# A change to a kernel

A Trainium2 kernel in raw Bass. Each change is traced through the code before it is run; then its result is given, and at the end why.

## The inputs

From the reference program:

~~~python
kernel_name = 'mk_seq_postln_d1_jaxref_r8_f57cc1'
~~~

The reference program's inputs, by name, type and shape:

~~~text
L0_attn_hidden_states: float32 [2, 512, 512]
L0_attn_up_w: float32 [128, 512]
L0_attn_gate_w: float32 [128, 512]
L0_attn_local_point: float32 [128]
L0_attn_local_approx_output: float32 [512, 128]
L0_attn_fuse_weight: float32 [512, 128, 6]
L0_attn_discount_factor: float32 [6]
L0_attn_ffn_gate_w: float32 [1248, 512]
L0_attn_ffn_up_w: float32 [1248, 512]
L0_attn_ffn_down_w: float32 [512, 1248]
L0_ffn_w1: float32 [1376, 512]
L0_ffn_w2: float32 [1376, 512]
L0_ffn_w3: float32 [512, 1376]
~~~

## The kernel

This version passes the check below. Lines that stand in the diff are not repeated here, as marked.

~~~python
from contextlib import ExitStack
import numpy as np
import concourse.bass as bass
from concourse import mybir
F32 = mybir.dt.float32
F32R = mybir.dt.float32r
BF16 = mybir.dt.bfloat16
ALU = mybir.AluOpType
ACT = mybir.ActivationFunctionType
AX_X = mybir.AxisListType.X
P = 128
TOK = 1024
D = 512
DC = D // P
HALF = 512
TT = TOK // P
S = 128
G = 6
F1 = 1248
F2 = 1376
C1 = -(-F1 // P)
C2 = -(-F2 // P)
KEEP_FROM = 5
THD = 2.5
EPS = 1e-5
BLOCK = 64
TINY = 1.1754943508222875e-38
CODE = np.array([-1.0, -0.6961928009986877, -0.5250730514526367, -0.39491748809814453, -0.28444138169288635,
                 -0.18477343022823334, -0.09105003625154495, 0.0, 0.07958029955625534, 0.16093020141124725,
                 0.24611230194568634, 0.33791524171829224, 0.44070982933044434, 0.5626170039176941,
                 0.7229568362236023, 1.0], dtype=np.float32)
BOUND = (CODE[:-1] + CODE[1:]) * np.float32(0.5)
NB = len(BOUND)
STEEP = 2.0 ** 60
def code_rises():
    rises = []
    for k in range(NB):
        r = np.float32(CODE[k + 1] - CODE[k])
        near = (r, np.nextafter(r, np.float32(2)), np.nextafter(r, np.float32(0)))
        rises.append(float([x for x in near if np.float32(CODE[k] + x) == CODE[k + 1]][0]))
    return rises
# ... lines 42 to 60 stand in the diff
        nonlocal done
# ... lines 62 to 95 stand in the diff
            return ctx.enter_context(nc.sbuf_tensor(name, shape, dt))
        def sem(name):
            return ctx.enter_context(nc.semaphore(name))
        x_hi, x_lo = sb("x_hi", [P, DC, TOK], F32R), sb("x_lo", [P, DC, TOK], F32R)
        R = sb("R", [P, TT, D])
        h = sb("h", [P, C2 * TOK])
        w_hi, w_lo = sb("w_hi", [P, 2, 1024], F32R), sb("w_lo", [P, 2, 1024], F32R)
        l_hi, l_lo = sb("l_hi", [P, 2, TOK], F32R), sb("l_lo", [P, 2, TOK], F32R)
        w3T = sb("w3T", [P, C2 * D])
        Q = sb("Q", [P, C2, UW])
        acc = sb("acc", [P, 2, UW])
        NR = 3
        relu = sb("relu", [P, NR, UW], BF16)
        amax, rcp = sb("amax", [P, UNITS, UW // BLOCK]), sb("rcp", [P, UNITS, UW // BLOCK])
        ident = sb("ident", [P, P])
        point_sb, disc, fact = sb("point_sb", [P, 1]), sb("disc", [P, G]), sb("fact", [P, G])
        stats, mv = sb("stats", [P, TT, 6]), sb("mv", [P, TT, 2])
        std = sb("std", [P, 5, TT])
        PS = ctx.enter_context(nc.psum_tensor("PS", [P, 8, 512], F32))
        xT_raw = h[:, 0:DC * TOK].rearrange("p (c t) -> p c t", c=DC)
        up, delta, ta, tb, kept = (h[:, (DC + i) * TOK:(DC + i + 1) * TOK] for i in range(5))
        term_tile = [up, ta, tb, ta, tb, ta, tb]
        def w_raw(j):
            return w3T[:, (j % RAW_SLOTS) * 1024:(j % RAW_SLOTS) * 1024 + 1024]
        def job_shape(j):
            kind, f = JOBS[j]
            if kind in ("pre",):
                return P, 2 * DC * P
            if kind == "fuse":
# ... lines 125 to 133 stand in the diff
        s_R = sem("s_R")
        s_raw = [sem(f"s_raw{i}") for i in range(RAW_SLOTS)]
        s_q = [sem(f"s_q{i}") for i in range(C2)]
        s_out = sem("s_out")
        s_fact = sem("s_fact")
        s_xh, s_xl = sem("s_xh"), sem("s_xl")
        s_whi = sem("s_whi")
        s_wlo = sem("s_wlo")
        s_wlo4 = sem("s_wlo4")
# ... lines 143 to 148 stand in the diff
        s_keep = sem("s_keep")
        s_pair = sem("s_pair")
        s_silu = sem("s_silu")
        s_h = sem("s_h")
        s_l_used = sem("s_l_used")
        s_tile = sem("s_tile")
        s_y = sem("s_y")
        s_st, s_ln, s_sqrt, s_norm = sem("s_st"), sem("s_ln"), sem("s_sqrt"), sem("s_norm")
        s_xtr = sem("s_xtr")
        s_prep = sem("s_prep")
        s_nrm = sem("s_nrm")
        s_relu = sem("s_relu")
        s_step = sem("s_step")
        s_dq = sem("s_dq")
        s_tr = sem("s_tr")
        s_w3tr = sem("s_w3tr")
# ... lines 165 to 175 stand in the diff
            kind, f = JOBS[j - 2]
            if kind == "pre":
                eng.wait_ge(s_pre, 1)
            elif kind in ("in", "nf4in"):
                eng.wait_ge(s_pair, 2 * (f + 1) + (2 * C1 if kind == "nf4in" else 0))
            else:
# ... lines 182 to 194 stand in the diff
                kind, f = JOBS[j]
                if j >= RAW_SLOTS:
                    sp.wait_ge(s_wlo, j - RAW_SLOTS + 1)
                p, n = job_shape(j)
                src = {"pre": lambda: w_pre, "fuse": lambda: w_fuse[f], "in": lambda: w_in[:, f * 1024:f * 1024 + n],
# ... lines 200 to 215 stand in the diff
                load_job(j)
            sp.dma_start(R[:], xN).then_inc(s_R, 16)
            sp.dma_start(ident[:], ident_in).then_inc(s_ident, 16)
            for u in range(2, C2):
                load_unit(u)
            for j in range(RAW_SLOTS, RAW_JOBS):
# ... lines 222 to 229 stand in the diff
            sp.wait_ge(s_out, 16 * TT)
        @block.scalar
        def _(act):
            def copy(dst, src, **kw):
                return nc.scalar.activation(dst, src, ACT.Copy, **kw)
            def step_functions(key):
# ... lines 236 to 247 stand in the diff
                act.wait_ge(s_raw[j % RAW_SLOTS], 16 * (j // RAW_SLOTS + 1))
                wait_w_slot(act, j)
# ... lines 250 to 256 stand in the diff
            def silu(i, layer):
                f, half, g = i // 2, i % 2, i + (layer - 1) * 2 * C1
                p, bank = rows(f, F1 if layer == 1 else F2), 2 * ((i + 1) % 3)
                act.wait_ge(s_pair, g + 1)
                if layer == 2 and i == 0:
# ... lines 262 to 274 stand in the diff
                act.wait_ge(s_t, m + 1)
                if m >= 2:
                    wait_stage2(act, m - 2)
                scale = {} if m == 0 else {"scale": fact[:, m - 1:m]}
                copy(l_hi[:, m % 2, :], term_tile[m], **scale).then_inc(s_lhi, 1)
                step_functions(("term", m))
            split_raw(JOB["in", 0])
            for i in range(2 * C1):
                if i % 2 == 0 and i // 2 + 1 < C1:
                    split_raw(JOB["in", i // 2 + 1])
                step_functions(("pair", 1, i))
                silu(i, 1)
            for f in range(C1):
# ... lines 288 to 294 stand in the diff
                j, m = JOB["nf4in", f], rows(f, F2)
                act.wait_ge(s_tr, f + 1)
                wait_w_slot(act, j)
                copy(w_hi[:, j % 2, 0:2 * DC * m].rearrange("p (c m) -> p c m", m=m),
                     PS[:, 6:8, :].rearrange("p b (c m) -> p (b c) m", m=P)[:, :, 0:m]).then_inc(s_whi, 1)
            split_nf4(0)
            for t in range(TT):
                act.wait_ge(s_xtr, t + 1)
                copy(x_hi[:, :, t * P:(t + 1) * P],
                     PS[:, t % 6, :].rearrange("p (c t) -> p c t", c=DC)).then_inc(s_xh, 1)
            for i in range(2 * C2):
                step_functions(("pair", 2, i))
                silu(i, 2)
# ... lines 308 to 327 stand in the diff
                                     ACT.Sqrt).then_inc(s_sqrt, 1)
        @block.vector
        def _(dve):
            v = nc.vector
            small = [0]
            def link(ins):
                small[0] += 1
# ... lines 335 to 364 stand in the diff
                        v.scalar_tensor_tensor(sum_, step, RISE[k], sum_, ALU.min, ALU.add).then_inc(s_step, 1)
            def gate_times_up(i, layer):
                f, half, g = i // 2, i % 2, i + (layer - 1) * 2 * C1
                p, bank = rows(f, F1 if layer == 1 else F2), 2 * ((i + 1) % 3)
                hv = h[0:p, f * TOK + half * HALF:f * TOK + (half + 1) * HALF]
                dve.wait_ge(s_silu, g + 1)
                v.tensor_tensor(hv, PS[0:p, bank + 1, :], hv, ALU.mult).then_inc(s_h, 1)
            def add_tiles(n0, tiles):
# ... lines 373 to 382 stand in the diff
                for t in tiles:
                    dve.wait_ge(s_st, small[0])
                    ins = v.bn_aggr(mv[:, t, :], stats[:, t, :])
                    ins.then_inc(s_st, 1)
                small[0] += len(tiles)
                dve.wait_ge(s_st, small[0])
                var, root, inv, tmp, tmp2 = (std[:, r, a:b] for r in range(5))
                v.tensor_scalar(var, mv[:, a:b, 1], EPS, None, ALU.add).then_inc(s_ln, 1)
                dve.wait_ge(s_sqrt, sq)
                link(v.reciprocal(inv, root))
                link(v.tensor_tensor(tmp, inv, inv, ALU.mult))
                link(v.tensor_tensor(tmp2, tmp, var, ALU.mult))
                link(v.tensor_scalar(tmp, tmp2, -0.5, 1.5, ALU.mult, ALU.add))
                link(v.tensor_tensor(tmp2, inv, tmp, ALU.mult))
                for t in tiles:
                    v.tensor_scalar(R[:, t, :], R[:, t, :], mv[:, t, 0:1], std[:, 4, t:t + 1], ALU.subtract,
                                    ALU.mult).then_inc(s_norm, 1)
            for c in range(DC):
# ... lines 401 to 406 stand in the diff
            v.tensor_scalar(delta, PS[:, 2:4, :].rearrange("p b n -> p (b n)"), point_sb[:, 0:1], None,
                            ALU.subtract).then_inc(s_pre_read, 1)
            dve.wait_ge(s_pre_read, 1)
            v.scalar_tensor_tensor(kept, delta, THD, delta, ALU.is_le, ALU.mult).then_inc(s_keep, 1)
            dve.wait_ge(s_keep, 1)
            v.scalar_tensor_tensor(kept, delta, -THD, kept, ALU.is_ge, ALU.mult).then_inc(s_keep, 1)
            for m in range(G + 1):
                if m < G:
                    dve.wait_ge(s_t, m + 1)
                    if m >= 2:
                        dve.wait_ge(s_lhi, m)
                    if m + 1 == KEEP_FROM:
                        dve.wait_ge(s_keep, 2)
                    v.tensor_tensor(term_tile[m + 1], term_tile[m], kept if m + 1 == KEEP_FROM else delta,
                                    ALU.mult).then_inc(s_t, 1)
                dve.wait_ge(s_lhi, m + 1)
                if m == 1:
                    dve.wait_ge(s_fact, 1)
                if m >= 2:
                    wait_stage2(dve, m - 2)
                scale = 1.0 if m == 0 else fact[:, m - 1:m]
                v.scalar_tensor_tensor(l_lo[:, m % 2, :], term_tile[m], scale, l_hi[:, m % 2, :].bitcast(F32),
                                       ALU.mult, ALU.subtract).then_inc(s_llo_t, 1)
                add_steps(("term", m))
            dve.wait_ge(s_R, 16)
            add_tiles(0, range(TT))
            for i in range(2 * C1):
                add_steps(("pair", 1, i))
# ... lines 435 to 444 stand in the diff
                wait_w_slot(dve, j)
                n = 2 * DC * m
                v.tensor_tensor(w_lo[:, j % 2, 0:n].rearrange("p (c m) -> p c m", m=m),
                                PS[:, 6:8, :].rearrange("p b (c m) -> p (b c) m", m=P)[:, :, 0:m],
                                w_hi[:, j % 2, 0:n].bitcast(F32).rearrange("p (c m) -> p c m", m=m),
                                ALU.subtract).then_inc(s_wlo4, 1)
            lo_nf4(0)
            for t in range(TT):
                dve.wait_ge(s_xh, DC + t + 1)
                v.tensor_tensor(x_lo[:, :, t * P:(t + 1) * P],
                                PS[:, t % 6, :].rearrange("p (c t) -> p c t", c=DC),
                                x_hi[:, :, t * P:(t + 1) * P].bitcast(F32), ALU.subtract).then_inc(s_xl, 1)
            for i in range(2 * C2):
                add_steps(("pair", 2, i))
# ... lines 459 to 470 stand in the diff
            def scale_units(key):
# ... lines 472 to 488 stand in the diff
                wait_w_slot(pool, j)
# ... lines 490 to 502 stand in the diff
            lo_raw(JOB["in", 0])
            for i in range(2 * C1):
                if i % 2 == 0 and i // 2 + 1 < C1:
                    lo_raw(JOB["in", i // 2 + 1])
                scale_units(("pair", 1, i))
            for f in range(C1):
# ... lines 509 to 533 stand in the diff
                    pe.wait_ge(s_wlo4, JOBS[j][1] + 1)
                else:
                    pe.wait_ge(s_wlo, lo_jobs_raw(j))
            def project(j, kind, half, bank, m):
                wh = w_hi[:, j % 2, 0:2 * DC * m].rearrange("p (g c m) -> p g c m", g=2, c=DC)
                wl = w_lo[:, j % 2, 0:2 * DC * m].rearrange("p (g c m) -> p g c m", g=2, c=DC)
                for c in range(DC):
                    xs = slice(half * HALF, (half + 1) * HALF)
                    last = product(PS[0:m, bank, :], wh[:, kind, c, :], wl[:, kind, c, :], x_hi[:, c, xs],
                                   x_lo[:, c, xs], c == 0, c == DC - 1)
                return last
            def pair(i, layer, job):
                f, half, m = i // 2, i % 2, rows(i // 2, F1 if layer == 1 else F2)
                bank = 2 * ((i + 1) % 3)
                if half == 0:
                    wait_job(job)
                if i >= 3:
                    pe.wait_ge(s_h, i - 2 + (layer - 1) * 2 * C1)
                elif layer == 1:
                    pe.wait_ge(s_y, bank + 2)
                else:
                    pe.wait_ge(s_xl, DC + (4 if i == 0 else TT))
                project(job, 0, half, bank, m)
                last = project(job, 1, half, bank + 1, m)
# ... lines 558 to 582 stand in the diff
                    for c in range(DC):
                        last = t_.transpose(PS[:, 6 + g_, c * P:c * P + m],
                                            Q[0:m, f, g_ * D + c * P:g_ * D + (c + 1) * P], ident[0:m, 0:m])
                last.then_inc(s_tr, 1)
            wait_job(0)
            wh0 = w_hi[:, 0, :].rearrange("p (g c m) -> p g c m", g=2, c=DC)
            wl0 = w_lo[:, 0, :].rearrange("p (g c m) -> p g c m", g=2, c=DC)
            for c in range(DC):
                pe.wait_ge(s_xh, c + 1)
                pe.wait_ge(s_xl, c + 1)
                for kind in range(2):
                    for half in range(2):
                        xs = slice(half * HALF, (half + 1) * HALF)
                        last = product(PS[:, 2 * kind + half, :], wh0[:, kind, c, :], wl0[:, kind, c, :],
                                       x_hi[:, c, xs], x_lo[:, c, xs], c == 0, c == DC - 1)
            last.then_inc(s_pre, 1)
            pe.wait_ge(s_pre_read, 1)
            for m in range(G + 1):
                stage2(("fuse", m), m == 0, m == G)
            for i in range(2 * C1):
                pair(i, 1, JOB["in", i // 2])
            pe.wait_ge(s_h, 2 * C1)
            for f in range(C1):
                stage2(("out", f), f == 0, f == C1 - 1)
            pe.wait_ge(s_ident, 16)
            pe.wait_ge(s_y, 2 * TT)
            transpose_nf4(0)
            for t in range(TT):
                pe.wait_ge(s_norm, t + 1)
                if t >= 6:
                    pe.wait_ge(s_xl, DC + t - 5)
                for c in range(DC):
                    last = t_.transpose(PS[:, t % 6, c * P:(c + 1) * P], R[:, t, c * P:(c + 1) * P], ident[:])
                last.then_inc(s_xtr, 1)
            for i in range(2 * C2):
# ... lines 618 to 640 stand in the diff
    import concourse.bacc as bacc
    from concourse.bass_utils import run_bass_kernel_spmd
    def a(t):
        return np.asarray(t)
    def chunks_in(*ws):
        width = ws[0].shape[0]
        parts = []
        for f in range(-(-width // P)):
            m = min(P, width - f * P)
            both = np.stack([w[f * P:f * P + m].reshape(m, DC, P) for w in ws])
            parts.append(both.transpose(3, 0, 2, 1).reshape(P, 2 * DC * m))
        return np.ascontiguousarray(np.concatenate(parts, axis=1))
    x = a(L0_attn_hidden_states)
    x2 = x.reshape(TOK, D)
    fuse = a(L0_attn_fuse_weight)
    arrays = {
        "xT": np.ascontiguousarray(x2.T.reshape(DC, P, TOK).transpose(1, 0, 2)),
        "xN": np.ascontiguousarray(x2.reshape(TT, P, D).transpose(1, 0, 2)),
        "w_pre": chunks_in(a(L0_attn_up_w), a(L0_attn_gate_w)),
        "w_fuse": np.ascontiguousarray(np.stack([a(L0_attn_local_approx_output).T]
                                                + [fuse[:, :, g].T for g in range(G)])),
        "w_in": chunks_in(a(L0_attn_ffn_gate_w), a(L0_attn_ffn_up_w)),
        "w_out": np.ascontiguousarray(a(L0_attn_ffn_down_w).T),
        "point": a(L0_attn_local_point).reshape(S, 1),
        "discount": a(L0_attn_discount_factor).reshape(1, G),
        "w1": np.ascontiguousarray(a(L0_ffn_w1)),
        "w2": np.ascontiguousarray(a(L0_ffn_w2)),
        "w3": np.ascontiguousarray(a(L0_ffn_w3)).reshape(D // 2, PAIR),
        "ident_in": np.eye(P, dtype=np.float32),
    }
    nc = bacc.Bacc("TRN2", target_bir_lowering=False, num_devices=1)
    args = {name: nc.dram_tensor(name, v.shape, mybir.dt.from_np(v.dtype), kind="ExternalInput").ap()
            for name, v in arrays.items()}
    out = nc.dram_tensor("out", (TOK, D), F32, kind="ExternalOutput").ap()
    build(nc, **args, out=out)
    r = run_bass_kernel_spmd(nc, [arrays], core_ids=[0])
    return r.results[0]["out"].reshape(x.shape)
~~~

## The check

Each version is built for the chip and then run in the instruction-level simulator with its race detector on. The run must end, and the outputs must be finite and agree with the reference within bounds. A version can fail by a data race, a semaphore race, a deadlock, NaN or inf, wrong values, a read of memory that it has not written, or a refusal by the build. The simulator fills memory that was never written with NaN and refuses most reads of bytes that still belong to an earlier tile.

## Change 1, to the kernel above

~~~diff
--- before.py
+++ after.py
@@ -42,19 +42,25 @@
 RISE = code_rises()
 UW = 1024
 PAIR = 2 * F2
-W3_UNITS = [(q, a, min(UW, PAIR - a)) for q in range(2) for a in range(0, PAIR, UW)]
-UNITS = C2 + len(W3_UNITS)
-def unit_shape(u):
-    if u < C2:
-        return u, min(P, F2 - u * P), UW
-    q, a, width = W3_UNITS[u - C2]
-    return 3 * q + a // UW, P, width
+PAIR_BLOCKS = PAIR // BLOCK
+ROW_BLOCKS = PAIR_BLOCKS // 2
+W3_PARTS = 3
+NARROW = ROW_BLOCKS // W3_PARTS
+UNITS = C2 + 2 * W3_PARTS
+def unit_rows(u):
+    return min(P, F2 - u * P) if u < C2 else P
+def unit_width(u):
+    return UW if u < C2 or (u - C2) % W3_PARTS == 2 else 2 * NARROW * BLOCK
+def w3_unit_of(q, c):
+    return C2 + W3_PARTS * q + min(2, (2 * c + 2) // NARROW)
 STEPS = [(u, k) for _, u, k in sorted((NB * u + 1.8 * k, u, k) for u in range(UNITS) for k in range(NB))]
 FIRST = {u: STEPS.index((u, 0)) for u in range(UNITS)}
 LAST = {u: STEPS.index((u, NB - 1)) for u in range(UNITS)}
-PREP = {u: max(0, FIRST[u] - 8) for u in range(UNITS)}
+LEAD = 6
+PREP = {u: max(0, FIRST[u] - LEAD) for u in range(UNITS)}
 PREPS = {s: [u for u in range(UNITS) if PREP[u] == s] for s in range(len(STEPS))}
-TERM_STEPS, PAIR_STEPS, DOWN_STEPS, FFN_STEPS = 3, 4.25, 4, 5
+START_STEPS, TERM_STEPS, PAIR_STEPS, DOWN_STEPS, NORM_STEPS, FFN_STEPS, LAST_STEPS = 8, 3, 4.25, 4, 2, 4, 2.3
+AHEAD = 2
 def deal():
     done, plan = 0, {}
     def give(key, upto):
@@ -62,34 +68,46 @@
         upto = min(len(STEPS), max(done, int(upto)))
         plan[key] = (done, upto)
         done = upto
+    give("start", START_STEPS)
     for m in range(G + 1):
         give(("term", m), done + TERM_STEPS)
     base = done
     for i in range(2 * C1):
         give(("pair", 1, i), base + PAIR_STEPS * (i + 1))
+    base = done
     for f in range(C1):
-        give(("down", 1, f), done + DOWN_STEPS)
-    give(("norm", 1), max(done, LAST[0] + 1))
+        give(("down", 1, f), base + DOWN_STEPS * (f + 1))
+    give("norm", max(done + NORM_STEPS, LAST[0] + 1))
     base = done
     for i in range(2 * C2):
-        f = i // 2
-        need = LAST[min(f + 1, C2 - 1)] + 1 if i % 2 == 0 else 0
-        most = PREP[C2] if i < 3 else PREP[C2 + 3] if i < 9 else len(STEPS)
+        need = LAST[min(i // 2 + 1, C2 - 1)] + 1 if i % 2 == 0 else 0
+        most = PREP[C2] if i < 3 else PREP[C2 + W3_PARTS] if i < 9 else len(STEPS)
         give(("pair", 2, i), min(max(base + FFN_STEPS * (i + 1), need), most))
-    give(("w3", 0), LAST[C2 + 2] + 1)
-    give(("w3", 1), len(STEPS))
+    give("w3", LAST[w3_unit_of(0, AHEAD - 1)] + 1)
+    base = done
+    for n in range(2 * C2):
+        ahead = min(n + AHEAD, 2 * C2 - 1)
+        give(("down", 2, n), max(base + LAST_STEPS * (n + 1), LAST[w3_unit_of(ahead // C2, ahead % C2)] + 1))
+    assert done == len(STEPS)
     return plan
 PLAN = deal()
 JOBS = ([("pre", 0)] + [("fuse", m) for m in range(G + 1)] + [("in", f) for f in range(C1)]
-        + [("out", f) for f in range(C1)] + [("nf4in", f) for f in range(C2)] + [("nf4out", f) for f in range(C2)])
+        + [("out", f) for f in range(C1)] + [("nf4in", f) for f in range(C2)]
+        + [("nf4out", n) for n in range(2 * C2)])
 JOB = {job: j for j, job in enumerate(JOBS)}
 RAW_JOBS = 1 + (G + 1) + 2 * C1
 RAW_SLOTS = 5
 LHS = {("fuse", m): m for m in range(G + 1)}
 LHS.update({("out", f): G + 1 + f for f in range(C1)})
-LHS.update({("nf4out", f): G + 1 + C1 + f for f in range(C2)})
+LHS.update({("nf4out", n): G + 1 + C1 + n for n in range(2 * C2)})
+LASTS = [G, G + C1, G + C1 + C2, G + C1 + 2 * C2]
+ADD_FIRST = C2
+VECTOR_LO = C2 + 6
 def rows(f, width):
     return min(P, width - f * P)
+def job_rows(job):
+    kind, f = job
+    return P if kind == "fuse" else rows(f, F1) if kind == "out" else rows(f % C2, F2)
 def build(nc, xT, xN, w_pre, w_fuse, w_in, w_out, point, discount, w1, w2, w3, ident_in, out):
     with ExitStack() as ctx:
         def sb(name, shape, dt=F32):
@@ -125,9 +143,7 @@
                 return P, D
             if kind == "in":
                 return P, 2 * DC * rows(f, F1)
-            if kind == "nf4in":
-                return P, 2 * DC * rows(f, F2)
-            return rows(f, F1 if kind == "out" else F2), D
+            return rows(f, F1), D
         s_point = sem("s_point")
         s_ident = sem("s_ident")
         s_x = [sem(f"s_x{c}") for c in range(DC)]
@@ -143,6 +159,7 @@
         s_lhi = sem("s_lhi")
         s_llo_t = sem("s_llo_t")
         s_llo_h = sem("s_llo_h")
+        s_llo_v = sem("s_llo_v")
         s_pre = sem("s_pre")
         s_pre_read = sem("s_pre_read")
         s_t = sem("s_t")
@@ -165,11 +182,10 @@
         s_w3T = sem("s_w3T")
         block = ctx.enter_context(nc.Block())
         def wait_stage2(eng, n):
-            lasts = [G, G + C1, G + C1 + C2]
-            if n in lasts:
-                eng.wait_ge(s_tile, TT * (lasts.index(n) + 1))
+            if n in LASTS:
+                eng.wait_ge(s_tile, TT * (LASTS.index(n) + 1))
             else:
-                eng.wait_ge(s_l_used, n + 1 - sum(1 for x in lasts if x < n))
+                eng.wait_ge(s_l_used, n + 1 - sum(1 for x in LASTS if x < n))
         def wait_w_slot(eng, j):
             if j < 2:
                 return
@@ -182,13 +198,44 @@
                 wait_stage2(eng, LHS[JOBS[j - 2]])
         def lo_jobs_raw(j):
             return sum(1 for kind, _ in JOBS[:j + 1] if kind != "nf4in")
-        def quant_view(u):
-            slot, p, width = unit_shape(u)
-            return Q[0:p, slot, 0:width]
-        def scale_view(t, u):
-            _, p, width = unit_shape(u)
-            n = width // BLOCK
-            return t[0:p, u, 0:n].unsqueeze(2).broadcast_to([p, n, BLOCK])
+        def unit_count(u):
+            return sum(2 if x >= C2 and (x - C2) % W3_PARTS == 2 else 1 for x in range(u + 1))
+        def scaled(u):
+            return 3 * unit_count(u)
+        normalised = quantised = unit_count
+        def w3_tile(q):
+            return Q[:, W3_PARTS * q:W3_PARTS * (q + 1), :].rearrange("p a n -> p (a n)")
+        def unit_read(u):
+            if u < C2:
+                return Q[0:unit_rows(u), u, :]
+            q, a = divmod(u - C2, W3_PARTS)
+            row = ROW_BLOCKS * BLOCK
+            if a < 2:
+                return w3_tile(q)[:, 0:2 * row].rearrange("p (r n) -> p r n", r=2)[
+                    :, :, a * NARROW * BLOCK:(a + 1) * NARROW * BLOCK]
+            return w3_tile(q)[:, BLOCK:BLOCK + 2 * row].rearrange("p (r n) -> p r n", r=2)[
+                :, :, (2 * NARROW - 1) * BLOCK:]
+        def unit_parts(u):
+            p = unit_rows(u)
+            if u < C2:
+                return [(Q[0:p, u, :].rearrange("p (b e) -> p b e", e=BLOCK), 0, UW // BLOCK)]
+            q, a = divmod(u - C2, W3_PARTS)
+            if a < 2:
+                return [(unit_read(u).rearrange("p r (b e) -> p r b e", e=BLOCK), 0, 2 * NARROW)]
+            first = w3_tile(q)[:, 2 * NARROW * BLOCK:3 * NARROW * BLOCK]
+            second = w3_tile(q)[:, PAIR - (NARROW + 1) * BLOCK:PAIR]
+            return [(first.rearrange("p (b e) -> p b e", e=BLOCK), 0, NARROW),
+                    (second.rearrange("p (b e) -> p b e", e=BLOCK), NARROW + 1, NARROW + 1)]
+        def per_block(t, u, b, n):
+            v = t[0:unit_rows(u), u, b:b + n]
+            return v.rearrange("p (r b) -> p r b", r=2) if n == 2 * NARROW else v
+        def spread(t, u, b, n):
+            v, p = per_block(t, u, b, n), unit_rows(u)
+            if n == 2 * NARROW:
+                return v.unsqueeze(3).broadcast_to([p, 2, NARROW, BLOCK])
+            return v.unsqueeze(2).broadcast_to([p, n, BLOCK])
+        def out_bank(q, t):
+            return t // 2 if q == 0 else (4, 5, 0, 1)[t // 2]
         @block.sync
         def _(sp):
             def load_job(j):
@@ -200,16 +247,15 @@
                        "out": lambda: w_out[f * P:f * P + p, :]}[kind]()
                 sp.dma_start(w_raw(j)[0:p, 0:n], src).then_inc(s_raw[j % RAW_SLOTS], 16)
             def load_unit(u):
-                _, p, _ = unit_shape(u)
+                p = unit_rows(u)
                 sp.dma_start(Q[0:p, u, 0:D], w1[u * P:u * P + p, :]).then_inc(s_q[u], 16)
                 sp.dma_start(Q[0:p, u, D:2 * D], w2[u * P:u * P + p, :]).then_inc(s_q[u], 16)
             load_job(0)
             for c in range(DC):
                 sp.dma_start(xT_raw[:, c, :], xT[:, c, :]).then_inc(s_x[c], 16)
-                if c == 0:
-                    load_unit(0)
-                    sp.dma_start(point_sb[:], point).then_inc(s_point, 16)
-                    sp.dma_start(disc[:], discount.broadcast_to([P, G])).then_inc(s_point, 16)
+            sp.dma_start(point_sb[:], point).then_inc(s_point, 16)
+            sp.dma_start(disc[:], discount.broadcast_to([P, G])).then_inc(s_point, 16)
+            load_unit(0)
             load_job(1)
             load_unit(1)
             for j in range(2, RAW_SLOTS):
@@ -222,8 +268,7 @@
                 load_job(j)
             for q in range(2):
                 sp.wait_ge(s_tr, 3 * q + 3)
-                sp.dma_start(Q[:, 3 * q:3 * q + 3, :].rearrange("p a n -> p (a n)")[:, 0:PAIR],
-                             w3[q * P:(q + 1) * P, :]).then_inc(s_q[3 * q], 16)
+                sp.dma_start(w3_tile(q)[:, 0:PAIR], w3[q * P:(q + 1) * P, :]).then_inc(s_q[3 * q], 16)
             for t in range(TT):
                 sp.wait_ge(s_norm, TT + t + 1)
                 sp.dma_start(out[t * P:(t + 1) * P, :], R[:, t, :]).then_inc(s_out, 16)
@@ -236,12 +281,17 @@
                 a, b = PLAN[key]
                 for s in range(a, b):
                     u, k = STEPS[s]
-                    _, p, width = unit_shape(u)
+                    p, width = unit_rows(u), unit_width(u)
                     if k == 0:
-                        act.wait_ge(s_nrm, u + 1)
+                        act.wait_ge(s_nrm, normalised(u))
+                        if u >= C2 and (u - C2) % W3_PARTS == 2:
+                            act.wait_ge(s_dq, quantised(u - 2))
                     if s >= NR:
                         act.wait_ge(s_step, s - NR + 1)
-                    nc.scalar.activation(relu[0:p, s % NR, 0:width], quant_view(u), ACT.Relu, scale=STEEP,
+                    dst = relu[0:p, s % NR, 0:width]
+                    if u >= C2:
+                        dst = dst.rearrange("p (r n) -> p r n", r=2)
+                    nc.scalar.activation(dst, unit_read(u), ACT.Relu, scale=STEEP,
                                          bias=float(-BOUND[k]) * STEEP).then_inc(s_relu, 1)
             def split_raw(j):
                 p, n = job_shape(j)
@@ -250,7 +300,7 @@
                 copy(w_hi[0:p, j % 2, 0:n], w_raw(j)[0:p, 0:n]).then_inc(s_whi, 1)
             def split_h(job):
                 kind, f = job
-                p, n = rows(f, F1 if kind == "out" else F2), LHS[job]
+                f, p, n = f % C2, job_rows(job), LHS[job]
                 act.wait_ge(s_h, 2 * (f + 1) + (2 * C1 if kind == "nf4out" else 0))
                 wait_stage2(act, n - 2)
                 copy(l_hi[0:p, n % 2, :], h[0:p, f * TOK:(f + 1) * TOK]).then_inc(s_lhi, 1)
@@ -262,13 +312,14 @@
                     act.wait_ge(s_llo_h, C1)
                 nc.scalar.activation(h[0:p, f * TOK + half * HALF:f * TOK + (half + 1) * HALF], PS[0:p, bank, :],
                                      ACT.Silu).then_inc(s_silu, 1)
-            act.wait_ge(s_point, 32)
-            nc.scalar.activation(fact[:], disc[:], ACT.Exp, scale=-1.0).then_inc(s_fact, 1)
             for c in range(DC):
                 act.wait_ge(s_x[c], 16)
                 copy(x_hi[:, c, :], xT_raw[:, c, :]).then_inc(s_xh, 1)
                 if c == 0:
                     split_raw(0)
+            act.wait_ge(s_point, 32)
+            nc.scalar.activation(fact[:], disc[:], ACT.Exp, scale=-1.0).then_inc(s_fact, 1)
+            step_functions("start")
             act.wait_ge(s_fact, 1)
             for m in range(G + 1):
                 split_raw(JOB["fuse", m])
@@ -288,7 +339,7 @@
                 split_raw(JOB["out", f])
                 split_h(("out", f))
                 step_functions(("down", 1, f))
-            step_functions(("norm", 1))
+            step_functions("norm")
             act.wait_ge(s_ln, 1)
             nc.scalar.activation(std[:, 1, :], std[:, 0, :], ACT.Sqrt).then_inc(s_sqrt, 1)
             def split_nf4(f):
@@ -308,20 +359,25 @@
                 if i % 2 == 0 and i // 2 + 1 < C2:
                     split_nf4(i // 2 + 1)
             act.wait_ge(s_wlo, RAW_JOBS)
-            for q in range(2):
-                step_functions(("w3", q))
-                for c in range(C2):
-                    m, n = rows(c, F2), q * C2 + c
-                    act.wait_ge(s_w3tr, n + 1)
-                    dst = w3T[0:m, c * D + q * 2 * P:c * D + (q + 1) * 2 * P].rearrange("p (j r) -> p r j", r=2)
-                    copy(dst, PS[0:m, 6 + n % 2, 0:2 * P].rearrange("p (r j) -> p r j", r=2)).then_inc(s_w3T, 1)
-            for c in range(C2):
-                j, p = JOB["nf4out", c], rows(c, F2)
-                if c == 0:
-                    act.wait_ge(s_w3T, 2 * C2)
+            step_functions("w3")
+            def fetch_w3(n):
+                q, c = divmod(n, C2)
+                m = rows(c, F2)
+                act.wait_ge(s_w3tr, n + 1)
+                dst = w3T[0:m, c * D + q * 2 * P:c * D + (q + 1) * 2 * P].rearrange("p (j r) -> p r j", r=2)
+                copy(dst, PS[0:m, 6 + n % 2, 0:2 * P].rearrange("p (r j) -> p r j", r=2)).then_inc(s_w3T, 1)
+            for n in range(AHEAD):
+                fetch_w3(n)
+            for n in range(2 * C2):
+                j, p, (q, c) = JOB["nf4out", n], job_rows(("nf4out", n)), divmod(n, C2)
+                step_functions(("down", 2, n))
+                if n + AHEAD < 2 * C2:
+                    fetch_w3(n + AHEAD)
+                act.wait_ge(s_w3T, n + 1)
                 wait_w_slot(act, j)
-                copy(w_hi[0:p, j % 2, 0:D], w3T[0:p, c * D:(c + 1) * D]).then_inc(s_whi, 1)
-                split_h(("nf4out", c))
+                copy(w_hi[0:p, j % 2, 0:2 * P],
+                     w3T[0:p, c * D + q * 2 * P:c * D + (q + 1) * 2 * P]).then_inc(s_whi, 1)
+                split_h(("nf4out", n))
             for b in range(2):
                 act.wait_ge(s_ln, 2 + b)
                 nc.scalar.activation(std[:, 1, 4 * b:4 * b + 4], std[:, 0, 4 * b:4 * b + 4],
@@ -335,30 +391,31 @@
                 ins.then_inc(s_st, 1)
                 dve.wait_ge(s_st, small[0])
             def scales(u):
-                slot, p, width = unit_shape(u)
-                n = width // BLOCK
-                if u < C2:
-                    dve.wait_ge(s_q[u], 32)
-                else:
-                    dve.wait_ge(s_q[3 * W3_UNITS[u - C2][0]], 48)
-                v.tensor_reduce(amax[0:p, u, 0:n], quant_view(u).rearrange("p (b e) -> p b e", e=BLOCK), AX_X,
-                                ALU.max, apply_absolute_value=True).then_inc(s_prep, 1)
-                dve.wait_ge(s_prep, 3 * u + 1)
-                v.tensor_scalar(rcp[0:p, u, 0:n], amax[0:p, u, 0:n], TINY, None, ALU.max).then_inc(s_prep, 1)
-                dve.wait_ge(s_prep, 3 * u + 2)
-                v.reciprocal(rcp[0:p, u, 0:n], rcp[0:p, u, 0:n]).then_inc(s_prep, 1)
+                p, done = unit_rows(u), scaled(u - 1)
+                dve.wait_ge(s_q[u if u < C2 else W3_PARTS * ((u - C2) // W3_PARTS)], 32 if u < C2 else 48)
+                parts = unit_parts(u)
+                for blocks, b, n in parts:
+                    v.tensor_reduce(per_block(amax, u, b, n), blocks, AX_X, ALU.max,
+                                    apply_absolute_value=True).then_inc(s_prep, 1)
+                for i, (_, b, n) in enumerate(parts):
+                    dve.wait_ge(s_prep, done + i + 1)
+                    v.tensor_scalar(rcp[0:p, u, b:b + n], amax[0:p, u, b:b + n], TINY, None,
+                                    ALU.max).then_inc(s_prep, 1)
+                for i, (_, b, n) in enumerate(parts):
+                    dve.wait_ge(s_prep, done + len(parts) + i + 1)
+                    v.reciprocal(rcp[0:p, u, b:b + n], rcp[0:p, u, b:b + n]).then_inc(s_prep, 1)
             def add_steps(key):
                 a, b = PLAN[key]
                 for s in range(a, b):
                     for u in PREPS[s]:
                         scales(u)
                     u, k = STEPS[s]
-                    _, p, width = unit_shape(u)
+                    p, width = unit_rows(u), unit_width(u)
                     sum_, step = acc[0:p, u % 2, 0:width], relu[0:p, s % NR, 0:width]
                     dve.wait_ge(s_relu, s + 1)
                     if k == 0:
                         if u >= 2:
-                            dve.wait_ge(s_dq, u - 1)
+                            dve.wait_ge(s_dq, quantised(u - 2))
                         v.tensor_scalar(sum_, step, RISE[0], float(CODE[0]), ALU.min, ALU.add).then_inc(s_step, 1)
                     else:
                         dve.wait_ge(s_step, STEPS.index((u, k - 1)) + 1)
@@ -373,10 +430,10 @@
                 for t in tiles:
                     dve.wait_ge(s_tile, n0 + t + 1)
                     v.tensor_tensor(R[:, t, :], PS[:, t, :], R[:, t, :], ALU.add).then_inc(s_y, 1)
-            def layernorm(n0, y0, sq, tiles):
+            def layernorm(n0, added, sq, tiles):
                 a, b = tiles[0], tiles[-1] + 1
                 for t in tiles:
-                    dve.wait_ge(s_y, y0 + t + 1)
+                    dve.wait_ge(s_y, added[t])
                     ins = v.bn_stats(stats[:, t, :], R[:, t, :])
                     small[0] += 1
                     ins.then_inc(s_st, 1)
@@ -401,6 +458,7 @@
                 dve.wait_ge(s_xh, c + 1)
                 v.tensor_tensor(x_lo[:, c, :], xT_raw[:, c, :], x_hi[:, c, :].bitcast(F32),
                                 ALU.subtract).then_inc(s_xl, 1)
+            add_steps("start")
             dve.wait_ge(s_point, 32)
             dve.wait_ge(s_pre, 1)
             v.tensor_copy(up, PS[:, 0:2, :].rearrange("p b n -> p (b n)")).then_inc(s_t, 1)
@@ -435,10 +493,10 @@
                 gate_times_up(i, 1)
             for f in range(C1):
                 add_steps(("down", 1, f))
-            add_steps(("norm", 1))
             dve.wait_ge(s_y, TT)
             add_tiles(TT, range(TT))
-            layernorm(0, TT, 1, range(TT))
+            layernorm(0, [TT + t + 1 for t in range(TT)], 1, range(TT))
+            add_steps("norm")
             def lo_nf4(f):
                 j, m = JOB["nf4in", f], rows(f, F2)
                 dve.wait_ge(s_whi, j + 1)
@@ -459,12 +517,28 @@
                 gate_times_up(i, 2)
                 if i % 2 == 0 and i // 2 + 1 < C2:
                     lo_nf4(i // 2 + 1)
-            for q in range(2):
-                add_steps(("w3", q))
+            add_steps("w3")
+            def add_columns(q, b):
+                cols = slice(q * 2 * P, (q + 1) * 2 * P)
+                dve.wait_ge(s_tile, TT * (2 + q) + 2 * b + 2)
+                rv = R[:, 2 * b:2 * b + 2, cols]
+                v.tensor_tensor(rv, PS[:, out_bank(q, 2 * b), :].rearrange("p (t n) -> p t n", t=2), rv,
+                                ALU.add).then_inc(s_y, 1)
+            for n in range(2 * C2):
+                add_steps(("down", 2, n))
+                if n == ADD_FIRST:
+                    for b in range(TT // 2):
+                        add_columns(0, b)
+                if n >= VECTOR_LO:
+                    c, l, p = n % C2, LHS["nf4out", n], job_rows(("nf4out", n))
+                    dve.wait_ge(s_lhi, l + 1)
+                    wait_stage2(dve, l - 2)
+                    v.tensor_tensor(l_lo[0:p, l % 2, :], h[0:p, c * TOK:(c + 1) * TOK],
+                                    l_hi[0:p, l % 2, :].bitcast(F32), ALU.subtract).then_inc(s_llo_v, 1)
             for b in range(2):
-                tiles = range(4 * b, 4 * b + 4)
-                add_tiles(2 * TT, tiles)
-                layernorm(TT, 2 * TT, 2 + b, tiles)
+                for i in range(2):
+                    add_columns(1, 2 * b + i)
+                layernorm(TT, [2 * TT + TT // 2 + t // 2 + 1 for t in range(TT)], 2 + b, range(4 * b, 4 * b + 4))
         @block.gpsimd
         def _(pool):
             g = nc.gpsimd
@@ -472,17 +546,17 @@
                 a, b = PLAN[key]
                 for s in range(a, b):
                     for u in PREPS[s]:
-                        _, p, width = unit_shape(u)
-                        pool.wait_ge(s_prep, 3 * u + 3)
-                        q = quant_view(u).rearrange("p (b e) -> p b e", e=BLOCK)
-                        g.tensor_tensor(q, q, scale_view(rcp, u), ALU.mult).then_inc(s_nrm, 1)
+                        pool.wait_ge(s_prep, scaled(u))
+                        for blocks, b0, n in unit_parts(u):
+                            g.tensor_tensor(blocks, blocks, spread(rcp, u, b0, n), ALU.mult).then_inc(s_nrm, 1)
                     u, k = STEPS[s]
                     if k == NB - 1:
-                        _, p, width = unit_shape(u)
                         pool.wait_ge(s_step, s + 1)
-                        g.tensor_tensor(quant_view(u).rearrange("p (b e) -> p b e", e=BLOCK),
-                                        acc[0:p, u % 2, 0:width].rearrange("p (b e) -> p b e", e=BLOCK),
-                                        scale_view(amax, u), ALU.mult).then_inc(s_dq, 1)
+                        for blocks, b0, n in unit_parts(u):
+                            codes = acc[0:unit_rows(u), u % 2, b0 * BLOCK:(b0 + n) * BLOCK]
+                            codes = (codes.rearrange("p (r b e) -> p r b e", r=2, e=BLOCK) if n == 2 * NARROW
+                                     else codes.rearrange("p (b e) -> p b e", e=BLOCK))
+                            g.tensor_tensor(blocks, codes, spread(amax, u, b0, n), ALU.mult).then_inc(s_dq, 1)
             def lo_raw(j):
                 p, n = job_shape(j)
                 pool.wait_ge(s_whi, j + 1)
@@ -490,13 +564,13 @@
                 g.tensor_tensor(w_lo[0:p, j % 2, 0:n], w_raw(j)[0:p, 0:n], w_hi[0:p, j % 2, 0:n].bitcast(F32),
                                 ALU.subtract).then_inc(s_wlo, 1)
             def lo_h(job):
-                kind, f = job
-                p, n = rows(f, F1 if kind == "out" else F2), LHS[job]
+                f, p, n = job[1] % C2, job_rows(job), LHS[job]
                 pool.wait_ge(s_lhi, n + 1)
                 wait_stage2(pool, n - 2)
                 g.tensor_tensor(l_lo[0:p, n % 2, :], h[0:p, f * TOK:(f + 1) * TOK],
                                 l_hi[0:p, n % 2, :].bitcast(F32), ALU.subtract).then_inc(s_llo_h, 1)
             lo_raw(0)
+            scale_units("start")
             for m in range(G + 1):
                 lo_raw(JOB["fuse", m])
                 scale_units(("term", m))
@@ -509,25 +583,26 @@
                 lo_raw(JOB["out", f])
                 lo_h(("out", f))
                 scale_units(("down", 1, f))
-            scale_units(("norm", 1))
+            scale_units("norm")
             for i in range(2 * C2):
                 scale_units(("pair", 2, i))
-            for q in range(2):
-                scale_units(("w3", q))
-            for c in range(C2):
-                j, p = JOB["nf4out", c], rows(c, F2)
+            scale_units("w3")
+            for n in range(2 * C2):
+                j, p, (q, c) = JOB["nf4out", n], job_rows(("nf4out", n)), divmod(n, C2)
+                scale_units(("down", 2, n))
                 pool.wait_ge(s_whi, j + 1)
                 wait_w_slot(pool, j)
-                g.tensor_tensor(w_lo[0:p, j % 2, 0:D], w3T[0:p, c * D:(c + 1) * D],
-                                w_hi[0:p, j % 2, 0:D].bitcast(F32), ALU.subtract).then_inc(s_wlo, 1)
-                lo_h(("nf4out", c))
+                g.tensor_tensor(w_lo[0:p, j % 2, 0:2 * P], w3T[0:p, c * D + q * 2 * P:c * D + (q + 1) * 2 * P],
+                                w_hi[0:p, j % 2, 0:2 * P].bitcast(F32), ALU.subtract).then_inc(s_wlo, 1)
+                if n < VECTOR_LO:
+                    lo_h(("nf4out", n))
         @block.tensor
         def _(pe):
             t_ = nc.tensor
-            def product(dst, a_hi, a_lo, b_hi, b_lo, start, stop):
-                t_.matmul(dst, a_hi, b_hi, start=start, stop=False)
-                t_.matmul(dst, a_hi, b_lo, start=False, stop=False)
-                return t_.matmul(dst, a_lo, b_hi, start=False, stop=stop)
+            def product(dst, a_hi, a_lo, b_hi, b_lo, start, stop, shared=False):
+                t_.matmul(dst, a_hi, b_hi, start=start, stop=False, skip_group_check=shared)
+                t_.matmul(dst, a_hi, b_lo, start=False, stop=False, skip_group_check=shared)
+                return t_.matmul(dst, a_lo, b_hi, start=False, stop=stop, skip_group_check=shared)
             def wait_job(j):
                 pe.wait_ge(s_whi, j + 1)
                 if JOBS[j][0] == "nf4in":
@@ -558,25 +633,33 @@
                 last.then_inc(s_pair, 1)
             def stage2(job, first, last_chunk):
                 kind, f = job
-                j, n = JOB[job], LHS[job]
-                p = P if kind == "fuse" else rows(f, F1 if kind == "out" else F2)
+                j, n, p = JOB[job], LHS[job], job_rows(job)
+                width = 2 * P if kind == "nf4out" else D
                 wait_job(j)
                 pe.wait_ge(s_lhi, n + 1)
                 if kind == "fuse":
                     pe.wait_ge(s_llo_t, n + 1)
+                elif kind == "nf4out" and f >= VECTOR_LO:
+                    pe.wait_ge(s_llo_v, f - VECTOR_LO + 1)
                 else:
                     pe.wait_ge(s_llo_h, n - G)
                 for t in range(TT):
                     ts = slice(t * P, (t + 1) * P)
-                    last = product(PS[:, t, :], l_hi[0:p, n % 2, ts], l_lo[0:p, n % 2, ts], w_hi[0:p, j % 2, 0:D],
-                                   w_lo[0:p, j % 2, 0:D], first, last_chunk)
+                    dst, start = PS[:, t, :], first
+                    if kind == "nf4out":
+                        if first and f >= C2 and t >= 4 and t % 2 == 0:
+                            pe.wait_ge(s_y, 2 * TT + t // 2 - 1)
+                        dst = PS[:, out_bank(f // C2, t), (t % 2) * width:(t % 2 + 1) * width]
+                        start = first and t % 2 == 0
+                    last = product(dst, l_hi[0:p, n % 2, ts], l_lo[0:p, n % 2, ts], w_hi[0:p, j % 2, 0:width],
+                                   w_lo[0:p, j % 2, 0:width], start, last_chunk, kind == "nf4out")
                     if last_chunk:
                         last.then_inc(s_tile, 1)
                     elif t == TT - 1:
                         last.then_inc(s_l_used, 1)
             def transpose_nf4(f):
                 m = rows(f, F2)
-                pe.wait_ge(s_dq, f + 1)
+                pe.wait_ge(s_dq, quantised(f))
                 if f >= 1:
                     pe.wait_ge(s_wlo4, f)
                 for g_ in range(2):
@@ -618,23 +701,25 @@
                 pair(i, 2, JOB["nf4in", i // 2])
                 if i % 2 == 0 and i // 2 + 1 < C2:
                     transpose_nf4(i // 2 + 1)
-            for q in range(2):
-                pe.wait_ge(s_dq, C2 + 3 * (q + 1))
-                tile = Q[:, 3 * q:3 * q + 3, :].rearrange("p a n -> p (a n)")
-                for c in range(C2):
-                    m, n = rows(c, F2), q * C2 + c
-                    if n >= 2:
-                        pe.wait_ge(s_w3T, n - 1)
-                    else:
-                        pe.wait_ge(s_wlo4, C2)
-                    for r in range(2):
-                        last = t_.transpose(PS[0:m, 6 + n % 2, r * P:(r + 1) * P],
-                                            tile[:, r * F2 + c * P:r * F2 + c * P + m], ident[:])
-                    last.then_inc(s_w3tr, 1)
+            def transpose_w3(n):
+                q, c = divmod(n, C2)
+                m = rows(c, F2)
+                pe.wait_ge(s_dq, quantised(w3_unit_of(q, c)))
+                if n >= 2:
+                    pe.wait_ge(s_w3T, n - 1)
+                else:
+                    pe.wait_ge(s_wlo4, C2)
+                for r in range(2):
+                    last = t_.transpose(PS[0:m, 6 + n % 2, r * P:(r + 1) * P],
+                                        w3_tile(q)[:, r * F2 + c * P:r * F2 + c * P + m], ident[:])
+                last.then_inc(s_w3tr, 1)
+            for n in range(AHEAD):
+                transpose_w3(n)
             pe.wait_ge(s_h, 2 * C1 + 2 * C2)
-            pe.wait_ge(s_w3T, 2 * C2)
-            for c in range(C2):
-                stage2(("nf4out", c), c == 0, c == C2 - 1)
+            for n in range(2 * C2):
+                if n + AHEAD < 2 * C2:
+                    transpose_w3(n + AHEAD)
+                stage2(("nf4out", n), n % C2 == 0, n % C2 == C2 - 1)
 def kernel(L0_attn_hidden_states, L0_attn_up_w, L0_attn_gate_w, L0_attn_local_point, L0_attn_local_approx_output,
            L0_attn_fuse_weight, L0_attn_discount_factor, L0_attn_ffn_gate_w, L0_attn_ffn_up_w, L0_attn_ffn_down_w,
            L0_ffn_w1, L0_ffn_w2, L0_ffn_w3):
~~~

### Trace

1. The diff, in order.
   - Plan constants: PAIR_BLOCKS, ROW_BLOCKS, NARROW and W3_PARTS replace W3_UNITS; LEAD goes from 8 to 6; START_STEPS, NORM_STEPS and LAST_STEPS are new; `deal()` gives "start", "norm", "w3" and ("down", 2, n).
   - JOBS, LHS and LASTS: nf4out becomes 2*C2 jobs of 256 columns.
   - Helpers: `unit_count`, `scaled`, `quantised`, `unit_read`, `unit_parts`, `spread`, `out_bank`; touch Q, amax, rcp, acc, s_prep, s_nrm, s_dq.
   - SP: unit 0, point and disc load after all of xT; w3 still loads behind s_tr.
   - ACT: step functions at "start", `fetch_w3`, and nf4out copies to w_hi[0:256].
   - DVE: `scales`, `add_steps`, the layernorm thresholds on s_y, `add_columns`, and l_lo on Vector with s_llo_v.
   - Pool: two-part units, w_lo of 256 columns, `lo_h` only for n < 17.
   - PE: `shared` product, half-bank outputs, `transpose_w3` interleaved with stage2.

2. Unit geometry. PAIR = 2752, so there are 43 blocks, ROW_BLOCKS = 21, NARROW = 7, C2 = 11, UNITS = 17. Part 0 holds blocks 0-6 and 21-27, part 1 holds 7-13 and 28-34, part 2 holds 14-20 and 35-42. The sum 14+14+15 = 43 covers each block once. Widths are 896, 896 and 1024; the relu view splits them into 2 x 448 or 2 x 512, matching `unit_read`.

3. Does part 2 read a foreign block? `unit_read` starts at 64 + 13*64 = 896 and takes 512 columns, blocks 14-21. Block 21 belongs to part 0, whose Pool instruction writes it back. ACT waits `s_dq` at `quantised(u - 2)`, so that write has ended. The acc columns for it, 448-511, are skipped because the second part starts at b0 = 8. Closed.

4. Counts. `unit_count(12)` = 13 and `unit_count(13)` = 15. For unit 13 `done` = 39: the reduces reach 41, the clamps wait 40 and 41, the reciprocals wait 42 and 43, and the end is 45 = `scaled(13)`. Pool posts two increments to s_nrm and two to s_dq, which `normalised` and `quantised` count.

5. Transposes of w3. For c = 2, row 1 reads columns 1632-1759, blocks 25-27, part 0, and (2*2+2)//7 = 0. For c = 3, blocks 27-29 need part 1 and 8//7 = 1. For c = 6, 14//7 = 2. Each wait covers the last part read.

6. Now the plan itself. STEPS is sorted by 15u + 1.8k. Position of (11, 0), key 165: units 0 to 9 contribute all 150 steps, since (9, 14) has key 160.2. Unit 10 contributes k = 0..8, since 150 + 14.4 = 164.4 and k = 9 gives 166.2. So FIRST[11] = 159, and PREP[11] = 159 - 6 = 153.

7. The deal: "start" ends at 8. Seven terms of 3 end at 29. C1 = 10, so 20 pairs end at int(29 + 4.25*20) = 114. `base = done` is 114, and ("down", 1, 9) ends at 114 + 4*10 = 154. Its range is therefore (150, 154), which contains step 153. "norm" ends at 156. In layer 2 the cap `most = PREP[C2]` for i < 3 is 153, but `give` uses `max(done, int(upto))` and cannot take steps back. The final `assert` holds, because the last key reaches LAST[16] + 1 = 255, so the build does not stop there.

8. Is it harmful that step 153 falls in layer 1? `add_steps(("down", 1, 9))` runs `for u in PREPS[s]: scales(u)` at s = 153, with u = 11. `scales(11)` executes `dve.wait_ge(s_q[...], 32 if u < C2 else 48)` with index W3_PARTS*0 = 0 and value 48. `load_unit(0)` gives s_q[0] 16 twice, total 32. The third 16 comes only from the w3 load for q = 0.

9. What lets that load go? SP first runs `sp.wait_ge(s_tr, 3 * q + 3)`, which is 3. s_tr is posted by `last.then_inc(s_tr, 1)` in `transpose_nf4`. PE calls `transpose_nf4(0)` only after `pe.wait_ge(s_y, 2 * TT)`, that is 16. The second eight increments of s_y come from `add_tiles(TT, range(TT))` on Vector, which stands after the loop over ("down", 1, f). Vector is held inside that loop. The Trainium skill states each engine has its own instruction stream and meets others only through semaphores, and that the Vector queue is strict FIFO, so the later adds cannot overtake the held wait.

10. Could the count of the passing code show an error here? There the start was absent: 21 + 85 + 40 = 146, with PREP[11] = 159 - 8 = 151. Layer 1 ended at 146, below 151, and the cap then kept unit 11 back until i = 3, after s_tr could reach 3. The eight start steps move the end to 154 and the smaller lead moves PREP only to 153. The count is consistent with the passing version.

11. Other engines at that point: Pool at step 153 waits `s_prep` at scaled(11) = 36, which Vector never posts. ACT can run steps whose normalisation is done, then waits on s_ln or s_step. PE finishes the layer 1 down projection if Pool's earlier `lo_h(("out", 9))` is done, since it precedes `scale_units` of the same f, then stops on s_y. Nothing posts the missing increments.

12. Remaining places, briefly. Half-bank groups: `start` is set only for even t, and the odd half finds bits cleared by it and overwrites, as the Trainium skill's PSUM page describes for groups sharing a bank. `out_bank(1, t)` gives 4, 5, 0, 1, and banks 0 and 1 are guarded by s_y 17 at t = 4 and 18 at t = 6, the first two `add_columns(0, b)`. Vector's l_lo for n >= 17 has its own semaphore s_llo_v. No earlier fault appears.

13. Weighing: the cycle Vector (s_q[0] >= 48), SP (s_tr >= 3), PE (s_y >= 16), Vector holds on every schedule and lies in layer 1, ahead of all new w3 and output code. The forecast is that the run stops in a deadlock.

Verdict before the run: it deadlocks (chance of passing: 3 in 100).

### Result

The version deadlocked.

~~~text
DeadlockException: Deadlock detected!
simulate(): machine quiescent with 21 timeline(s) still parked — deadlock:
  core 0 I-134: parked on SemWait { wait: SyncWait { sync_type: semaphore, id: 154, ant_name: Some("s_tr"), wait_mode: sem_ge_imm, wait_value: Some(3), wait_reg: None }, receive_overhead_ns: 0 }
  core 0 I-1777: parked on SemWait { wait: SyncWait { sync_type: semaphore, id: 112, ant_name: Some("s_q0"), wait_mode: sem_ge_imm, wait_value: Some(48), wait_reg: None }, receive_overhead_ns: 7 }
  core 0 I-2543: parked on SemWait { wait: SyncWait { sync_type: semaphore, id: 149, ant_name: Some("s_prep"), wait_mode: sem_ge_imm, wait_value: Some(36), wait_reg: None }, receive_overhead_ns: 35 }
[cut]
~~~

## Trying a fix

Steps 8 and 9 found this fault: I-1777, s_q0 >= 48, is scales(11) in ("down", 1, 9); I-134, s_tr >= 3, is SP before the w3 load; I-2543, s_prep >= 36, is Pool for the same unit. Layer 1, "norm" included, must end by PREP[C2] = 153.

~~~diff
--- before.py
+++ after.py
@@ -77,5 +77,5 @@
     base = done
     for f in range(C1):
-        give(("down", 1, f), base + DOWN_STEPS * (f + 1))
+        give(("down", 1, f), min(base + DOWN_STEPS * (f + 1), PREP[C2] - NORM_STEPS))
     give("norm", max(done + NORM_STEPS, LAST[0] + 1))
     base = done
~~~

The down projection now ends at 151 and "norm" at 153, so scales(11) first runs at pair 3 of layer 2, after PE can post s_tr 3 from pair 2. ACT's two norm steps need only s_step 149 and 150, posted before Vector's layernorm. Layer 2 then ends at 241 and the last key still reaches 255. The chief risk is a race or shape fault in the new w3 and half-bank code, never reached before; recounting found none. Chance of passing: 80 in 100.

The patched version passed the check.

The run confirms the cure in the simulator; the patched version was not run on a chip. The patch cures the fault and adds no wait. `("down", 1, 9)` keeps only step 150 and gives up 151 to 153; "norm" keeps two steps, 151 and 152. The cap sits in the down loop alone: larger start, term or pair counts could still pass 153, since `give` cannot move back, and no `assert` tests that bound.

## Why change 1 failed

The rule that decides the case is in the code: no semaphore wait may depend on an increment that can come only after later work of the waiter. Here a number in the static plan decides on which side of that work the wait falls. The Trainium skill gives Vector a strict FIFO queue and keeps PE's matmuls in program order, so a chip would hang too (not run).

Before the change only the counts protected these lines. Layer 1 ended at 146, below its `PREP[11]` of 151, and the cap for i < 3 in layer 2 kept unit 11 back from there.

The trace in hindsight. The forecast of the trace was right. Steps 6 to 9 decided it, and they hold: 159, 153, the range 150 to 154 (end excluded), and the cycle of waits. Step 11 left the scalar engine's stop open as "s_ln or s_step"; by the code, steps 154 and 155 need `s_step` at 152 and 153, which Vector reaches, so it likely stops on `s_ln`. The failing run did not reach the regions of step 12. The patched version runs them and passes, which agrees with that step's reading.

To carry over. When a change adds steps to a static interleaving plan or alters its lead, recount the step at which each unit's preparation falls, and check that the load it waits for does not depend on later work of the same engine.
